# A change to a kernel

A Trainium2 kernel in raw Bass. Each change is traced through the code before it is run; then its result is given, and at the end why.

## The inputs

From the reference program:

~~~python
kernel_name = 'mk_adaln_ffn_d2_seqx_r4_f29fa9'
~~~

The reference program's inputs, by name, type and shape:

~~~text
x: float32 [8, 256, 1024]
condB_thresholds: float32 [8]
condB_deltas: float32 [8]
condB_zeropoints: float32 [8]
itok_B_0_2: int32 [8]
L0_ffn_router_w: float32 [4, 1024]
L0_ffn_A: float32 [4, 16, 1024]
L0_ffn_B: float32 [4, 1024, 16]
L1_cond_W: float32 [1024, 1024]
L1_cond_lora_A: float32 [5, 1024, 32]
L1_cond_lora_B_w: float32 [1024, 32]
L1_ffn_gate: float32 [8, 16]
L1_ffn_kernel: float32 [1024, 1024]
L1_ffn_bias: float32 [1024]
L1_ffn_lora_A: float32 [16, 32, 1024]
L1_ffn_lora_B: float32 [16, 1024, 32]
L1_ffn_lora_A_shared: float32 [32, 1024]
L1_ffn_lora_B_shared: float32 [1024, 32]
~~~

## The kernel

This version passes the check below.

~~~python
import numpy as np
import concourse.bass as bass
from concourse import mybir
F32 = mybir.dt.float32
F32R = mybir.dt.float32r
I16 = mybir.dt.int16
I32 = mybir.dt.int32
U8 = mybir.dt.uint8
ALU = mybir.AluOpType
ACT = mybir.ActivationFunctionType
AX = mybir.AxisListType.X
P = 128
BATCH = 8
TOK = 256
TT = TOK // P
D = 1024
KT = D // P
G = 8
E, R0 = 4, 16
ER = E * R0
RT = ER + E
R = 32
NL = 16
RG = P // NL
NG = R // RG
LAB = 5
HALF = D // 2
HALVES = 2
STEPS = HALVES * KT
BG = P // R
LEVELS = 63.0
TOP_K = 2.0
ZSLOTS = 3
LORA0 = 4.0
LORA1 = 0.5
def build(nc, a, out_t, itok):
    arena = [(nc.sbuf_base + 31) // 32 * 32]
    def place(name, shape, dt, at=None, after=0):
        size = int(np.prod(shape[1:])) * mybir.dt.size(dt)
        size = (size + 31) // 32 * 32
        if at is None:
            at = arena[0]
            arena[0] += size
        t = nc.alloc_sbuf_tensor_at(name, shape, dt, offset=at + after)
        return t[:], at
    p_hi, _ = place("p_hi", [P, HALVES, KT, HALF], F32R)
    p_lo, p_lo_at = place("p_lo", [P, HALVES, KT, HALF], F32R)
    p_hi_at = p_lo_at - HALVES * KT * HALF * 4
    half_bytes = KT * HALF * 4
    val, _ = place("val", [P, 3, KT, TOK], F32)
    absx, _ = place("absx", [P, KT, TOK], F32)
    level, _ = place("level", [P, 2, KT, TOK], I16)
    inside, _ = place("inside", [P, 2, KT, TOK], U8)
    xq, _ = place("xq", [P, 2, KT, TOK], F32)
    xbuf, xbuf_at = place("xbuf", [P, 2, KT, TOK], F32)
    x_hi, x_hi_at = place("x_hi", [P, 2, KT, TOK], F32R)
    x_lo, x_lo_at = place("x_lo", [P, 2, KT, TOK], F32R)
    ub, ub_at = place("ub", [P, 2, KT, 2 * R], F32)
    tb, tb_at = place("tb", [P, 2, D], F32)
    uall, _ = place("uall", [P, BATCH, KT, R], F32)
    ra, _ = place("ra", [P, KT, RT], F32)
    bet, bet_at = place("bet", [P, KT, 2 * ER], F32)
    mg, _ = place("mg", [P, TT, 2 * ER], F32)
    zt, zt_at = place("zt", [P, ZSLOTS, TOK], F32)
    ident, _ = place("ident", [P, P], F32R)
    bias, _ = place("bias", [P, KT], F32)
    par, _ = place("par", [P, 3, G], F32)
    thr, _ = place("thr", [P, G], F32)
    inv, _ = place("inv", [P, G], F32)
    shift, _ = place("shift", [P, G], F32)
    unshift, _ = place("unshift", [P, G], F32)
    width, _ = place("width", [P, G], F32)
    before, _ = place("before", [P, TT, E, E], F32)
    lg, _ = place("lg", [P, TT, E], F32)
    beats, _ = place("beats", [P, TT, E, E], F32)
    ties, _ = place("ties", [P, TT, E, E], F32)
    rank, _ = place("rank", [P, TT, E], F32)
    best, _ = place("best", [P, TT], F32)
    gap, _ = place("gap", [P, TT, E], F32)
    expo, _ = place("expo", [P, TT, E], F32)
    gates, _ = place("gates", [P, TT, E], F32)
    total, _ = place("total", [P, TT], F32)
    itok_sb, _ = place("itok_sb", [1, BATCH], I32)
    gate_rep, _ = place("gate_rep", [P, BATCH], F32)
    gsel, _ = place("gsel", [P, RG], F32)
    gmix, _ = place("gmix", [P, RG, BATCH], F32)
    la, _ = place("la", [P, NG, D], F32, p_hi_at)
    lb, _ = place("lb", [P, NG, D], F32, p_lo_at)
    kst, _ = place("kst", [P, KT, HALF], F32, p_hi_at, half_bytes)
    aefft, _ = place("aefft", [P, KT, BATCH * R], F32, p_lo_at, half_bytes)
    alt, _ = place("alt", [P, BATCH // BG, D], F32, p_lo_at, half_bytes + KT * BATCH * R * 4)
    kp_hi, _ = place("kp_hi", [P, KT, HALF], F32R, x_hi_at)
    kp_lo, _ = place("kp_lo", [P, KT, HALF], F32R, x_lo_at)
    w_bytes = KT * P * 4
    w_hi = [place(f"w_hi{i}", [P, KT, P], F32R, xbuf_at, 2 * i * w_bytes)[0] for i in range(2)]
    w_lo = [place(f"w_lo{i}", [P, KT, P], F32R, xbuf_at, (2 * i + 1) * w_bytes)[0] for i in range(2)]
    wst = [place(f"wst{i}", [P, KT, P], F32, at)[0] for i, at in enumerate((ub_at, bet_at))]
    ident_raw, _ = place("ident_raw", [P, P], F32, zt_at)
    tst, _ = place("tst", [P, 2, D], F32, tb_at)
    bw, bw_at = place("bw", [P, KT, P], F32)
    bu, _ = place("bu", [P, 2, 2 * R], F32, bw_at)
    cbd, _ = place("cbd", [P, BATCH // BG, P], F32, zt_at, TOK * 4)
    bdmask, _ = place("bdmask", [P, P], F32, zt_at, P * 4)
    bet_hi, _ = place("bet_hi", [P, KT, 2 * ER], F32R, xbuf_at, KT * TOK * 4)
    bet_lo, _ = place("bet_lo", [P, KT, 2 * ER], F32R, xbuf_at, KT * TOK * 4 + KT * 2 * ER * 4)
    assert arena[0] <= nc.sbuf_usable_end, (arena[0], nc.sbuf_usable_end)
    t_dram = nc.dram_tensor("t_dram", (R, BATCH, D), F32).ap()
    bank = [nc.alloc_psum_tensor(f"bank{i}", [P, HALF], F32)[:] for i in range(8)]
    obank, sbank = bank[0:4], bank[4:6]
    zbank, midbank = bank[6], bank[7]
    misc, cbank = zbank, midbank
    mgbank = midbank[:, HALF // 2:HALF]
    sem = nc.alloc_semaphore
    consts_in, lora_in, lb_in, shared_in, bw_in, itok_in, alt_in, ra_in = (
        sem(n) for n in ("consts_in", "lora_in", "lb_in", "shared_in", "bw_in", "itok_in", "alt_in", "ra_in"))
    xq_in = [sem("xq_in0"), sem("xq_in1")]
    k_in, w_in, bet_in = sem("k_in"), [sem("w_in0"), sem("w_in1")], sem("bet_in")
    par_in = sem("par_in")
    xbuf_in = [sem("xbuf_in0"), sem("xbuf_in1")]
    ub_in = [sem("ub_in0"), sem("ub_in1")]
    tb_in = [sem("tb_in0"), sem("tb_in1")]
    t_stored, v_moved = [sem("t_stored0"), sem("t_stored1")], sem("v_moved")
    out_stored = [sem("out_stored0"), sem("out_stored1")]
    ident_made = sem("ident_made")
    tables, table_step, gmix_made = sem("tables"), sem("table_step"), sem("gmix_made")
    afull, afree, tfull = sem("afull"), sem("afree"), sem("tfull")
    cfull, cbd_made = sem("cfull"), sem("cbd_made")
    vfull, v_made = sem("vfull"), sem("v_made")
    t_made = sem("t_made")
    kfull, k_sum, kp_hi_made, kp_lo_made = sem("kfull"), sem("k_sum"), sem("kp_hi_made"), sem("kp_lo_made")
    w_hi_made, w_lo_made = sem("w_hi_made"), sem("w_lo_made")
    ufull, u_made = sem("ufull"), sem("u_made")
    ofull, p_hi_made, ofree = sem("ofull"), sem("p_hi_made"), sem("ofree")
    abs_made, levels_made, raised = sem("abs_made"), sem("levels_made"), sem("raised")
    valued, masked, merged, q_made = sem("valued"), sem("masked"), sem("merged"), sem("q_made")
    mid_made, gate_step, gap_made, exp_made = sem("mid_made"), sem("gate_step"), sem("gap_made"), sem("exp_made")
    gates_made = sem("gates_made")
    mg_made, mgt_full, mgt_made = sem("mg_made"), sem("mgt_full"), sem("mgt_made")
    x_hi_made, x_lo_made = sem("x_hi_made"), sem("x_lo_made")
    bet_hi_made, bet_lo_made, bpfull, bp_made = sem("bet_hi_made"), sem("bet_lo_made"), sem("bpfull"), sem("bp_made")
    mg_zeroed = sem("mg_zeroed")
    bufull, bu_made = sem("bufull"), sem("bu_made")
    zfull, zt_made = sem("zfull"), sem("zt_made")
    XPARTS = 2
    XK = KT // XPARTS
    RING = len(obank)
    N_CONST = 6
    AHEAD = 10
    TAKEN = [2, 1, 2, 2, 1, 2, 2, 1, 2, 1, 0, 1, 1, 1, 0, 1, 2]
    ORDER = [(c, g) for c in range(BATCH) for g in range(G)]
    SLOTS = STEPS + BATCH * KT
    LAST = STEPS + (BATCH - 1) * KT - 2
    rest, room = len(ORDER) - AHEAD - sum(TAKEN), LAST + 1 - len(TAKEN)
    TAKEN += [(i + 1) * rest // room - i * rest // room for i in range(room)]
    TAKEN += [0] * (SLOTS - len(TAKEN))
    starts = [AHEAD + sum(TAKEN[:i]) for i in range(SLOTS + 1)]
    GROUPS = [ORDER[starts[i]:starts[i + 1]] for i in range(SLOTS)] + [[]]
    DONE = [max([-1] + [i for i in range(SLOTS) if (c, G - 1) in GROUPS[i]]) for c in range(BATCH)]
    MID = {d + 1: c for c, d in enumerate(DONE)}
    GATE = {d + 2: c for c, d in enumerate(DONE)}
    TURN = {d + 3: c for c, d in enumerate(DONE)}
    OUT = {d + 4 if c < ZSLOTS else max(d + 4, STEPS + (c - ZSLOTS + 1) * KT): c for c, d in enumerate(DONE)}
    XAT, ZAT = (3, 5), 5
    CLOSE = [0] * (BATCH - 1) + [3]
    def slot(b, j):
        return STEPS + b * KT + j
    def acc(c):
        return c % 2
    def turn(c, g):
        return acc(c) if g == 0 else 2 if g % 2 else 1 - acc(c)
    x_v = a["xt"].rearrange("(k p) t -> p k t", p=P)
    out_v = out_t.rearrange("(k p) t -> p k t", p=P)
    w_v = a["w"].rearrange("(o p) (i c) -> i p o c", p=P, c=P)
    k_v = a["k"].rearrange("(o p) (h c) -> h p o c", p=P, c=HALF)
    with nc.allow_non_contiguous_dma(reason="rows of 1 KB and small constants"), nc.Block() as block:
        @block.gpsimd
        def _(pool):
            for c in range(BATCH):
                if c >= 2:
                    pool.wait_ge(levels_made, (c - 1) * G)
                    pool.wait_ge(abs_made, c - 1)
                pool.dma_start(xq[:, c % 2], x_v[:, :, c * TOK:(c + 1) * TOK]).then_inc(xq_in[c % 2], 16)
        @block.sync
        def _(sp):
            sp.dma_start(par, a["par"]).then_inc(par_in, 16)
            sp.dma_start(tst[2 * R:3 * R, 0], a["as"]).then_inc(shared_in, 16)
            sp.dma_start(tst[2 * R:3 * R, 1], a["bst"]).then_inc(shared_in, 16)
            for dst, name in ((gate_rep, "gate_rep"), (gsel, "gsel"), (bdmask, "bdmask"), (ident_raw, "ident"),
                              (before, "before"), (bias, "bias")):
                sp.dma_start(dst, a[name]).then_inc(consts_in, 16)
            sp.dma_start(kst, k_v[0]).then_inc(k_in, 16)
            sp.dma_start(la, a["la"]).then_inc(lora_in, 16)
            sp.dma_start(itok_sb, itok).then_inc(itok_in, 16)
            sp.dma_start(bw, a["bw"]).then_inc(bw_in, 16)
            sp.dma_start(wst[0], w_v[0]).then_inc(w_in[0], 16)
            sp.dma_start(ra, a["ra"]).then_inc(ra_in, 16)
            sp.dma_start(lb, a["lb"]).then_inc(lb_in, 16)
            sp.wait_ge(itok_in, 16)
            label = [sp.value_load(itok_sb[0:1, b:b + 1], min_val=0, max_val=LAB - 1) for b in range(BATCH)]
            for b in range(BATCH):
                sp.dma_start(alt[b % BG * R:(b % BG + 1) * R, b // BG],
                             a["alt"][bass.ds(label[b], 1)].rearrange("o r i -> (o r) i")).then_inc(alt_in, 16)
            sp.dma_start(wst[1], w_v[1]).then_inc(w_in[1], 16)
            sp.wait_ge(kp_hi_made, KT)
            sp.wait_ge(kp_lo_made, KT)
            sp.wait_ge(vfull, 1)
            sp.dma_start(kst, k_v[1]).then_inc(k_in, 16)
            for g in range(NG):
                sp.wait_ge(t_made, 2 * (g + 1))
                sp.dma_start(t_dram[g * RG:(g + 1) * RG].rearrange("r b d -> (r b) d"), tst[0:2 * R, g % 2]).then_inc(t_stored[g % 2], 16)
            def adapters(b):
                s = b % 2
                sp.dma_start(ub[:, s, :, 0:R], uall[:, b]).then_inc(ub_in[s], 16)
                sp.dma_start(ub[:, s, :, R:2 * R], a["al"][bass.ds(label[b], 1)].rearrange("o p k r -> p (o k) r")).then_inc(ub_in[s], 16)
            def rows(b):
                sp.dma_start(tb[0:R, b % 2], t_dram[:, b]).then_inc(tb_in[b % 2], 16)
            for n in range(2, STEPS):
                sp.wait_ge(w_hi_made, n - 1)
                sp.wait_ge(w_lo_made, n - 1)
                sp.wait_ge(ufull, min(n - 1, KT))
                sp.dma_start(wst[n % 2], w_v[n % KT]).then_inc(w_in[n % 2], 16)
                if n == KT + 2:
                    for s in range(2):
                        sp.wait_ge(t_stored[s], 16 * NG // 2)
                    sp.wait_ge(kfull, HALVES * KT)
                    sp.wait_ge(v_made, HALVES)
                    for s in range(2):
                        sp.dma_start(tb[R:2 * R, s], tst[3 * R:4 * R, 0]).then_inc(v_moved, 16)
                        rows(s)
            sp.wait_ge(u_made, KT)
            for b in range(2):
                if b == 0:
                    sp.wait_ge(w_hi_made, STEPS - 1)
                    sp.wait_ge(w_lo_made, STEPS - 1)
                adapters(b)
            sp.wait_ge(w_hi_made, STEPS)
            sp.wait_ge(w_lo_made, STEPS)
            sp.dma_start(bet, a["bet"]).then_inc(bet_in, 16)
            sp.wait_ge(ofull, STEPS - 1)
            sp.dma_start(xbuf[:, 0], x_v[:, :, 0:TOK]).then_inc(xbuf_in[0], 16)
            sp.wait_ge(bpfull, HALVES)
            sp.dma_start(xbuf[:, 1], x_v[:, :, TOK:2 * TOK]).then_inc(xbuf_in[1], 16)
            for b in range(BATCH):
                for h in range(HALVES):
                    sp.wait_ge(ofree, STEPS + b * KT + (h + 1) * KT // 2)
                    half = slice(h * KT // 2, (h + 1) * KT // 2)
                    sp.dma_start(out_v[:, half, b * TOK:(b + 1) * TOK], xbuf[:, b % 2, half]).then_inc(out_stored[h], 16)
                    if b + 2 < BATCH:
                        if h == 0:
                            sp.wait_ge(zfull, b + 1)
                            adapters(b + 2)
                        else:
                            rows(b + 2)
                        sp.wait_ge(out_stored[h], 16 * (b + 1))
                        sp.dma_start(xbuf[:, b % 2, half], x_v[:, half, (b + 2) * TOK:(b + 3) * TOK]).then_inc(xbuf_in[b % 2], 16)
            for h in range(HALVES):
                sp.wait_ge(out_stored[h], 16 * BATCH)
        @block.scalar
        def _(act):
            def magnitude(c):
                if c:
                    act.wait_ge(q_made, c)
                nc.scalar.activation(absx, xq[:, c % 2], ACT.Abs).then_inc(abs_made, 1)
            def levels(c, g):
                if g == 0:
                    act.wait_ge(xq_in[c % 2], 16 * (c // 2 + 1))
                if c * G + g >= 2:
                    act.wait_ge(raised, c * G + g - 1)
                nc.scalar.activation(level[:, g % 2], xq[:, c % 2], ACT.Copy, scale=inv[:, g:g + 1]).then_inc(levels_made, 1)
            def raise_levels(c, g):
                act.wait_ge(levels_made, c * G + g + 1)
                if c and g == 2:
                    act.wait_ge(mid_made, c)
                elif g >= 3:
                    act.wait_ge(merged, c * (G - 1) + g - 2)
                elif c and g == 1:
                    act.wait_ge(merged, c * (G - 1))
                elif c and g == 0:
                    act.wait_ge(merged, c * (G - 1) - 1)
                nc.scalar.activation(val[:, turn(c, g)], level[:, g % 2], ACT.Relu, bias=shift[:, g:g + 1],
                                     scale=par[:, 1, g:g + 1]).then_inc(raised, 1)
            def quant(c, g):
                if c == 0 and g == 0:
                    levels(0, 0)
                    magnitude(0)
                if c and g == 1:
                    magnitude(c)
                if g + 1 < G:
                    levels(c, g + 1)
                elif c + 1 < BATCH:
                    levels(c + 1, 0)
                raise_levels(c, g)
            def weight_hi(n):
                act.wait_ge(w_in[n % 2], 16 * (n // 2 + 1))
                if n >= 2:
                    act.wait_ge(ofull, n - 1)
                nc.scalar.activation(w_hi[n % 2], wst[n % 2], ACT.Copy).then_inc(w_hi_made, 1)
            def kp_split(h):
                for o in range(KT):
                    act.wait_ge(k_sum, h * KT + o + 1)
                    if h == 1 and o == 0:
                        act.wait_ge(ofull, KT)
                    nc.scalar.activation(kp_hi[:, o], kst[:, o], ACT.Copy).then_inc(kp_hi_made, 1)
            def v_rows(h):
                act.wait_ge(vfull, h + 1)
                nc.scalar.activation(tst[3 * R:4 * R, 0, h * HALF:(h + 1) * HALF], misc[3 * R:4 * R], ACT.Copy,
                                     scale=LORA1).then_inc(v_made, 1)
            def gate_exp(c):
                act.wait_ge(gap_made, c + 1)
                nc.scalar.activation(expo, gap, ACT.Exp).then_inc(exp_made, 1)
            def gated_out(c):
                act.wait_ge(mgt_full, c + 1)
                if c >= ZSLOTS:
                    act.wait_ge(ofull, STEPS + (c - ZSLOTS + 1) * KT)
                nc.scalar.activation(zt[2 * R:P, c % ZSLOTS], mgbank[ER:2 * ER, 0:TOK], ACT.Copy).then_inc(mgt_made, 1)
            def gated_steps(k):
                if k in OUT:
                    gated_out(OUT[k])
                if k in GATE:
                    gate_exp(GATE[k])
            def x_part(c, p):
                act.wait_ge(xbuf_in[c % 2], 16 + 32 * (c // 2))
                act.wait_ge(ofull, STEPS + max(c - 1, 0) * KT)
                part = slice(p * XK, (p + 1) * XK)
                nc.scalar.activation(x_hi[:, c % 2, part], xbuf[:, c % 2, part], ACT.Copy).then_inc(x_hi_made, 1)
            def bu_out(c):
                act.wait_ge(bufull, c + 1)
                if c >= 2:
                    act.wait_ge(zfull, c - 1)
                nc.scalar.activation(bu[2 * R:P, c % 2], zbank[ER:2 * ER, TOK:TOK + 2 * R], ACT.Copy).then_inc(bu_made, 1)
            def bp_out(s):
                for h in range(HALVES):
                    act.wait_ge(bpfull, h + 1)
                    act.wait_ge(v_moved, 32)
                    nc.scalar.activation(tb[2 * R:P, s, h * HALF:(h + 1) * HALF], sbank[h][ER:2 * ER], ACT.Copy).then_inc(bp_made, 1)
            def rows_out(n):
                g, h = divmod(n, HALVES)
                act.wait_ge(tfull, n + 1)
                if g >= 2 and h == 0:
                    act.wait_ge(t_stored[g % 2], 16 * (g // 2))
                nc.scalar.activation(tst[0:2 * R, g % 2, h * HALF:(h + 1) * HALF], obank[n % RING][0:2 * R],
                                     ACT.Copy).then_inc(t_made, 1)
            act.wait_ge(tables, 1)
            quant(*ORDER[0])
            quant(*ORDER[1])
            kp_split(0)
            weight_hi(0)
            act.wait_ge(consts_in, 16 * N_CONST)
            nc.scalar.activation(ident, ident_raw, ACT.Copy).then_inc(ident_made, 1)
            quant(*ORDER[2])
            for m in range(KT // 2):
                act.wait_ge(afull, m + 1)
                for i in range(2):
                    last = nc.scalar.activation(
                        aefft[:, 2 * m + i].rearrange("p (b g r) -> p b g r", b=BATCH, g=NG),
                        obank[m][:, i * BATCH * R:(i + 1) * BATCH * R].rearrange("p (g r b) -> p b g r", g=NG, b=BATCH), ACT.Copy)
                last.then_inc(afree, 1)
                if m % 2:
                    quant(*ORDER[3 + m // 2])
            quant(*ORDER[5])
            for n in range(NG * HALVES):
                rows_out(n)
                if n % 2:
                    quant(*ORDER[6 + n // 2])
            v_rows(0)
            for c, g in GROUPS[0]:
                quant(c, g)
            def p_out(n):
                act.wait_ge(ofull, n + 1)
                h, i = divmod(n, KT)
                nc.scalar.activation(p_hi[:, h, i], obank[n % RING], ACT.Copy).then_inc(p_hi_made, 1)
            for n in range(STEPS):
                if n == KT:
                    kp_split(1)
                if n + 1 < STEPS:
                    weight_hi(n + 1)
                if n < KT:
                    act.wait_ge(ufull, n + 1)
                    nc.scalar.activation(uall[:, :, n], sbank[n % 2][:, 0:BATCH * R].rearrange("p (b r) -> p b r", b=BATCH),
                                         ACT.Copy).then_inc(u_made, 1)
                if n:
                    p_out(n - 1)
                if n == KT:
                    v_rows(1)
                for c, g in GROUPS[n + 1]:
                    quant(c, g)
                gated_steps(n)
            act.wait_ge(ofull, STEPS)
            act.wait_ge(bet_in, 16)
            nc.scalar.activation(bet_hi, bet, ACT.Copy).then_inc(bet_hi_made, 1)
            p_out(STEPS - 1)
            bu_out(0)
            for p in range(XPARTS):
                x_part(0, p)
            bp_out(0)
            def takes(b, j):
                closed = [[], list(range(CLOSE[b] + 1))] + [[m] for m in range(CLOSE[b] + 1, KT)]
                closed = [[]] * CLOSE[b] + closed
                return closed[j] if j + 1 < KT else closed[KT - 1] + closed[KT]
            for b in range(BATCH):
                for j in range(KT):
                    if j == CLOSE[b]:
                        act.wait_ge(zfull, b + 1)
                        if b >= ZSLOTS:
                            act.wait_ge(ofull, STEPS + (b - ZSLOTS + 1) * KT)
                        nc.scalar.activation(zt[0:2 * R, b % ZSLOTS], zbank[0:2 * R, 0:TOK], ACT.Copy).then_inc(zt_made, 1)
                    if b == 0 and j == 1:
                        bp_out(1)
                    for c, g in GROUPS[slot(b, j) + 1]:
                        quant(c, g)
                    for m in takes(b, j):
                        act.wait_ge(ofull, STEPS + b * KT + m + 1)
                        nc.scalar.activation(xbuf[:, b % 2, m], obank[m % RING][:, 0:TOK], ACT.Identity,
                                             bias=bias[:, m:m + 1]).then_inc(ofree, 1)
                    gated_steps(slot(b, j))
                    if b + 1 < BATCH and j in XAT:
                        x_part(b + 1, XAT.index(j))
                    if b + 1 < BATCH and j == ZAT:
                        bu_out(b + 1)
        @block.vector
        def _(dve):
            def value(c, g):
                dve.wait_ge(raised, c * G + g + 1)
                v = val[:, turn(c, g)]
                nc.vector.tensor_scalar(v, v, width[:, g:g + 1], unshift[:, g:g + 1], ALU.min, ALU.add).then_inc(valued, 1)
            def mask(c, g):
                if g == 1:
                    dve.wait_ge(abs_made, c + 1)
                    if c:
                        dve.wait_ge(merged, c * (G - 1))
                elif g >= 3:
                    dve.wait_ge(merged, c * (G - 1) + g - 2)
                nc.vector.tensor_scalar(inside[:, g % 2], absx, thr[:, g - 1:g], None, ALU.is_le).then_inc(masked, 1)
            def merge(c, g):
                dve.wait_ge(valued, c * G + g + 1)
                dve.wait_ge(masked, c * (G - 1) + g)
                if g >= 2:
                    dve.wait_ge(merged, c * (G - 1) + g - 1)
                nc.vector.copy_predicated(val[:, acc(c)], inside[:, g % 2], val[:, turn(c, g)]).then_inc(merged, 1)
            def finish(c):
                dve.wait_ge(merged, (c + 1) * (G - 1))
                nc.vector.scalar_tensor_tensor(val[:, acc(c)], absx, thr[:, G - 1:G], val[:, acc(c)],
                                               ALU.is_gt, ALU.mult).then_inc(q_made, 1)
            def quant(c, g):
                value(c, g)
                if g == 1:
                    mask(c, 1)
                if g and g + 1 < G:
                    mask(c, g + 1)
                if g:
                    merge(c, g)
                if g + 1 == G:
                    finish(c)
            def weight_lo(n):
                dve.wait_ge(w_hi_made, n + 1)
                if n >= 2:
                    dve.wait_ge(ofull, n - 1)
                nc.vector.tensor_tensor(w_lo[n % 2], wst[n % 2], w_hi[n % 2].bitcast(F32), ALU.subtract).then_inc(w_lo_made, 1)
            def k_add(h, o):
                dve.wait_ge(k_in, 16 * (h + 1))
                dve.wait_ge(kfull, h * KT + o + 1)
                update = zbank if h else sbank[o % 2]
                nc.vector.tensor_tensor(kst[:, o], update, kst[:, o], ALU.add).then_inc(k_sum, 1)
            def kp_lo_part(h):
                for o in range(KT):
                    dve.wait_ge(kp_hi_made, h * KT + o + 1)
                    nc.vector.tensor_tensor(kp_lo[:, o], kst[:, o], kp_hi[:, o].bitcast(F32), ALU.subtract).then_inc(kp_lo_made, 1)
            dve.wait_ge(par_in, 16)
            nc.vector.max(thr, par[:, 0])
            nc.vector.reciprocal(inv, par[:, 1])
            nc.vector.tensor_scalar(width, par[:, 1], LEVELS, None, ALU.mult)
            nc.vector.tensor_tensor(shift, par[:, 1], par[:, 2], ALU.mult).then_inc(table_step, 1)
            dve.wait_ge(table_step, 1)
            nc.vector.tensor_scalar(unshift, shift, -1.0, None, ALU.mult).then_inc(tables, 1)
            dve.wait_ge(consts_in, 16 * N_CONST)
            nc.vector.tensor_tensor(gmix, gate_rep.unsqueeze(1).to_broadcast([P, RG, BATCH]),
                                    gsel.unsqueeze(2).to_broadcast([P, RG, BATCH]), ALU.mult).then_inc(gmix_made, 1)
            nc.vector.memset(mg[:, :, 0:ER], 0.0).then_inc(mg_zeroed, 1)
            GATE_STEPS = 10
            def gate(c):
                done = [0]
                def then(ins):
                    done[0] += 1
                    ins.then_inc(gate_step, 1)
                    dve.wait_ge(gate_step, c * GATE_STEPS + done[0])
                mid = midbank[:, 0:TT * RT].rearrange("p (t m) -> p t m", t=TT)
                dve.wait_ge(mid_made, c + 1)
                then(nc.vector.tensor_copy(lg, mid[:, :, ER:RT]))
                then(nc.vector.reduce_max(best, lg, AX))
                nc.vector.tensor_tensor(gap, lg, best.unsqueeze(2).to_broadcast([P, TT, E]), ALU.subtract).then_inc(gap_made, 1)
                mine = lg.unsqueeze(3).to_broadcast([P, TT, E, E])
                other = lg.unsqueeze(2).to_broadcast([P, TT, E, E])
                then(nc.vector.tensor_tensor(ties, other, mine, ALU.is_equal))
                then(nc.vector.tensor_tensor(ties, ties, before, ALU.mult))
                then(nc.vector.tensor_tensor(beats, other, mine, ALU.is_gt))
                then(nc.vector.tensor_tensor(beats, beats, ties, ALU.add))
                then(nc.vector.reduce_sum(rank, beats, AX))
                dve.wait_ge(exp_made, c + 1)
                then(nc.vector.scalar_tensor_tensor(gates, rank, TOP_K, expo, ALU.is_lt, ALU.mult))
                then(nc.vector.reduce_sum(total, gates, AX))
                then(nc.vector.reciprocal(total, total))
                nc.vector.scalar_tensor_tensor(gates, gates, LORA0, total.unsqueeze(2).to_broadcast([P, TT, E]),
                                               ALU.mult, ALU.mult).then_inc(gates_made, 1)
                dve.wait_ge(gates_made, c + 1)
                nc.vector.tensor_tensor(mg[:, :, ER:2 * ER].rearrange("p t (e r) -> p t e r", e=E), mid[:, :, 0:ER].rearrange("p t (e r) -> p t e r", e=E),
                                        gates.unsqueeze(3).to_broadcast([P, TT, E, R0]), ALU.mult).then_inc(mg_made, 1)
            def x_part(c, p):
                dve.wait_ge(x_hi_made, c * XPARTS + p + 1)
                part = slice(p * XK, (p + 1) * XK)
                nc.vector.tensor_tensor(x_lo[:, c % 2, part], xbuf[:, c % 2, part], x_hi[:, c % 2, part].bitcast(F32),
                                        ALU.subtract).then_inc(x_lo_made, 1)
            quant(*ORDER[0])
            for o in range(KT):
                k_add(0, o)
            kp_lo_part(0)
            weight_lo(0)
            for i in range(1, 6):
                quant(*ORDER[i])
            dve.wait_ge(cfull, 1)
            for q in range(BATCH // BG):
                last = nc.vector.scalar_tensor_tensor(cbd[:, q], cbank[:, q * P:(q + 1) * P], LORA1, bdmask, ALU.mult, ALU.mult)
            last.then_inc(cbd_made, 1)
            for i in range(6, AHEAD):
                quant(*ORDER[i])
            def p_out(n):
                dve.wait_ge(p_hi_made, n + 1)
                h, i = divmod(n, KT)
                nc.vector.tensor_tensor(p_lo[:, h, i], obank[n % RING], p_hi[:, h, i].bitcast(F32), ALU.subtract).then_inc(ofree, 1)
            for n in range(STEPS):
                if 0 < n <= KT:
                    k_add(1, n - 1)
                if n == KT:
                    kp_lo_part(1)
                if n + 1 < STEPS:
                    weight_lo(n + 1)
                if n:
                    p_out(n - 1)
                for c, g in GROUPS[n]:
                    quant(c, g)
                if n in GATE:
                    gate(GATE[n])
            dve.wait_ge(bet_hi_made, 1)
            nc.vector.tensor_tensor(bet_lo, bet, bet_hi.bitcast(F32), ALU.subtract).then_inc(bet_lo_made, 1)
            p_out(STEPS - 1)
            for p in range(XPARTS):
                x_part(0, p)
            for b in range(BATCH):
                for j in range(KT):
                    for c, g in GROUPS[slot(b, j)]:
                        quant(c, g)
                    if slot(b, j) in GATE:
                        gate(GATE[slot(b, j)])
                    if b + 1 < BATCH and j - 1 in XAT:
                        x_part(b + 1, XAT.index(j - 1))
        @block.tensor
        def _(pe):
            mm = nc.tensor.matmul
            gm = gmix.rearrange("p r b -> p (r b)")
            pe.wait_ge(gmix_made, 1)
            def k_update(h, o):
                if h:
                    pe.wait_ge(k_in, 32)
                    pe.wait_ge(v_made, 1)
                    pe.wait_ge(k_sum, KT + o)
                elif o >= 2:
                    pe.wait_ge(k_sum, o - 1)
                mm(zbank if h else sbank[o % 2], tst[2 * R:3 * R, 0, o * P:(o + 1) * P], tst[2 * R:3 * R, 1, h * HALF:(h + 1) * HALF],
                   start=True, stop=True).then_inc(kfull, 1)
            def v_product(h):
                pe.wait_ge(k_sum, (h + 1) * KT)
                if h == 0:
                    pe.wait_ge(bw_in, 16)
                else:
                    pe.wait_ge(v_made, 1)
                for o in range(KT):
                    last = mm(misc, bw[:, o], kst[:, o], start=o == 0, stop=o == KT - 1)
                last.then_inc(vfull, 1)
            pe.wait_ge(shared_in, 32)
            pe.wait_ge(k_in, 16)
            for o in range(KT):
                k_update(0, o)
            pe.wait_ge(lora_in, 16)
            for o in range(KT):
                at = o % 2 * BATCH * R
                for g in range(NG):
                    last = mm(obank[o // 2][:, at + g * BATCH * RG:at + (g + 1) * BATCH * RG], la[:, g, o * P:(o + 1) * P], gm,
                              start=True, stop=True)
                if o % 2:
                    last.then_inc(afull, 1)
            v_product(0)
            pe.wait_ge(bw_in, 16)
            pe.wait_ge(afree, KT // 2)
            for o in range(KT):
                last = mm(cbank[:, 0:BATCH * R], bw[:, o], aefft[:, o], start=o == 0, stop=o == KT - 1)
            last.then_inc(cfull, 1)
            pe.wait_ge(lb_in, 16)
            for n in range(NG * HALVES):
                g, h = divmod(n, HALVES)
                if n >= RING:
                    pe.wait_ge(t_made, n - RING + 1)
                mm(obank[n % RING][0:2 * R], gm, lb[:, g, h * HALF:(h + 1) * HALF], start=True, stop=True).then_inc(tfull, 1)
            def mid(c):
                pe.wait_ge(q_made, c + 1)
                pe.wait_ge(ra_in, 16)
                if c:
                    pe.wait_ge(mgt_made, c)
                for t in range(TT):
                    for k in range(KT):
                        last = mm(midbank[:, t * RT:(t + 1) * RT], val[:, acc(c), k, t * P:(t + 1) * P], ra[:, k],
                                  start=k == 0, stop=k == KT - 1)
                last.then_inc(mid_made, 1)
            def gated_turn(c):
                pe.wait_ge(mg_made, c + 1)
                if c == 0:
                    pe.wait_ge(mg_zeroed, 1)
                for t in range(TT):
                    last = mm(mgbank[:, t * P:(t + 1) * P], mg[:, t], ident.bitcast(F32), start=True, stop=True)
                last.then_inc(mgt_full, 1)
            def z_begin(c):
                t = c % 2
                pe.wait_ge(ub_in[t], 32 * (c // 2 + 1))
                pe.wait_ge(bet_in, 16)
                if c:
                    pe.wait_ge(zt_made, c)
                    pe.wait_ge(bu_made, c)
                for k in range(KT):
                    last = mm(zbank[:, TOK:TOK + 2 * R], bet[:, k], ub[:, t, k], start=k == 0, stop=k == KT - 1)
                last.then_inc(bufull, 1)
                pe.wait_ge(xbuf_in[t], 16 + 32 * (c // 2))
                for k in range(KT):
                    mm(zbank[0:2 * R, 0:TOK], ub[:, t, k], xbuf[:, t, k], start=k == 0, stop=False)
            def z_end(c):
                pe.wait_ge(bu_made, c + 1)
                pe.wait_ge(mgt_made, c + 1)
                mm(zbank[0:2 * R, 0:TOK], bu[2 * R:P, c % 2], zt[2 * R:P, c % ZSLOTS], start=False, stop=True).then_inc(zfull, 1)
            pe.wait_ge(ident_made, 1)
            pe.wait_ge(alt_in, 16 * BATCH)
            pe.wait_ge(cbd_made, 1)
            for n in range(STEPS):
                h, i = divmod(n, KT)
                if h == 0:
                    pe.wait_ge(w_in[n % 2], 16 * (n // 2 + 1))
                    if i < 2:
                        pe.wait_ge(k_sum, KT - 1 + i)
                    else:
                        pe.wait_ge(u_made, i - 1)
                    for o in range(KT):
                        mm(sbank[i % 2][:, 0:BATCH * R], wst[n % 2][:, o], aefft[:, o], start=o == 0, stop=False)
                    for q in range(BATCH // BG):
                        last = mm(sbank[i % 2][:, q * P:(q + 1) * P], alt[:, q, i * P:(i + 1) * P], cbd[:, q],
                                  start=False, stop=q == BATCH // BG - 1)
                    last.then_inc(ufull, 1)
                pe.wait_ge(w_lo_made, n + 1)
                if n < RING:
                    pe.wait_ge(t_made, NG * HALVES - RING + 1 + n)
                else:
                    pe.wait_ge(ofree, n - RING + 1)
                for o in range(KT):
                    if i == 0:
                        pe.wait_ge(kp_lo_made, h * KT + o + 1)
                    mm(obank[n % RING], w_hi[n % 2][:, o], kp_hi[:, o], start=o == 0, stop=False)
                    mm(obank[n % RING], w_hi[n % 2][:, o], kp_lo[:, o], start=False, stop=False)
                    if o == 0 and i * P // HALF == h:
                        mm(obank[n % RING][:, i * P % HALF:i * P % HALF + P], ident, ident, start=False, stop=False)
                    last = mm(obank[n % RING], w_lo[n % 2][:, o], kp_hi[:, o], start=False, stop=o == KT - 1)
                last.then_inc(ofull, 1)
                if h == 0:
                    k_update(1, i)
                if n == KT - 1:
                    v_product(1)
                if n in MID:
                    mid(MID[n])
                if n in TURN:
                    gated_turn(TURN[n])
            z_begin(0)
            pe.wait_ge(bet_lo_made, 1)
            pe.wait_ge(k_sum, HALVES * KT)
            for h in range(HALVES):
                for k in range(KT):
                    pe.wait_ge(ofree, h * KT + k + 1)
                    mm(sbank[h], bet_hi[:, k], p_hi[:, h, k], start=k == 0, stop=False)
                    mm(sbank[h], bet_hi[:, k], p_lo[:, h, k], start=False, stop=False)
                    last = mm(sbank[h], bet_lo[:, k], p_hi[:, h, k], start=False, stop=k == KT - 1)
                last.then_inc(bpfull, 1)
            z_end(0)
            for b in range(BATCH):
                s = b % 2
                pe.wait_ge(x_lo_made, (b + 1) * XPARTS)
                for j in range(KT):
                    h, at = j // (KT // 2), j % (KT // 2) * P
                    pe.wait_ge(ofree, STEPS + b * KT + j - RING + 1)
                    o = obank[j % RING][:, 0:TOK]
                    for k in range(KT):
                        mm(o, p_hi[:, h, k, at:at + P], x_hi[:, s, k], start=k == 0, stop=False)
                        mm(o, p_hi[:, h, k, at:at + P], x_lo[:, s, k], start=False, stop=False)
                        mm(o, p_lo[:, h, k, at:at + P], x_hi[:, s, k], start=False, stop=False)
                    if j == CLOSE[b]:
                        if b:
                            z_end(b)
                        pe.wait_ge(zt_made, b + 1)
                        pe.wait_ge(tb_in[s], 16 * (b // 2 + 1))
                        pe.wait_ge(v_moved, 32)
                        pe.wait_ge(bp_made, HALVES * min(b + 1, 2))
                    for m in range(CLOSE[b] + 1) if j == CLOSE[b] else [j] if j > CLOSE[b] else []:
                        mm(obank[m % RING][:, 0:TOK], tb[:, s, m * P:(m + 1) * P], zt[:, b % ZSLOTS], start=False, stop=True).then_inc(ofull, 1)
                    if slot(b, j) in MID:
                        mid(MID[slot(b, j)])
                    if slot(b, j) in TURN:
                        gated_turn(TURN[slot(b, j)])
                    if b + 1 < BATCH and j == ZAT:
                        z_begin(b + 1)
def kernel(**inputs):
    import concourse.bacc as bacc
    from concourse.bass_utils import run_bass_kernel_spmd
    v = {k: np.asarray(x) for k, x in inputs.items()}
    c = np.ascontiguousarray
    i4, i16 = np.arange(E), np.arange(P)
    before = np.broadcast_to((i4[None, :] < i4[:, None]).astype(np.float32), (P, TT, E, E))
    arrays = {
        "xt": c(v["x"].reshape(BATCH * TOK, D).T),
        "par": c(np.broadcast_to(np.stack([v["condB_thresholds"], v["condB_deltas"], v["condB_zeropoints"]]), (P, 3, G))),
        "ra": c(np.concatenate([v["L0_ffn_A"].reshape(ER, D), v["L0_ffn_router_w"]]).reshape(RT, KT, P).transpose(2, 1, 0)),
        "bet": c(np.tile(v["L0_ffn_B"].reshape(E, KT, P, R0).transpose(2, 1, 0, 3).reshape(P, KT, ER), (1, 1, 2))),
        "w": c(v["L1_cond_W"]),
        "k": c(v["L1_ffn_kernel"]),
        "as": c(v["L1_ffn_lora_A_shared"]),
        "bst": c(v["L1_ffn_lora_B_shared"].T),
        "la": c(v["L1_ffn_lora_A"].transpose(1, 0, 2).reshape(NG, P, D).transpose(1, 0, 2)),
        "lb": c(v["L1_ffn_lora_B"].transpose(2, 0, 1).reshape(NG, P, D).transpose(1, 0, 2)),
        "gate_rep": c(np.tile(v["L1_ffn_gate"].T, (RG, 1))),
        "bw": c(np.tile(v["L1_cond_lora_B_w"].reshape(KT, P, R).transpose(1, 0, 2), (1, 1, BG))),
        "al": c(v["L1_cond_lora_A"].reshape(LAB, KT, P, R).transpose(0, 2, 1, 3)),
        "alt": c(v["L1_cond_lora_A"].transpose(0, 2, 1)),
        "bias": c(v["L1_ffn_bias"].reshape(KT, P).T),
        "gsel": (i16[:, None] // NL == np.arange(RG)[None, :]).astype(np.float32),
        "bdmask": (i16[:, None] // R == i16[None, :] // R).astype(np.float32),
        "ident": np.eye(P, dtype=np.float32),
        "before": c(before),
        "itok": c(v["itok_B_0_2"].reshape(1, BATCH)),
    }
    nc = bacc.Bacc("TRN2", target_bir_lowering=False, num_devices=1)
    aps = {k: nc.dram_tensor(f"{k}_in", x.shape, mybir.dt.from_np(x.dtype), kind="ExternalInput").ap() for k, x in arrays.items()}
    out_t = nc.dram_tensor("out_t", (D, BATCH * TOK), F32, kind="ExternalOutput").ap()
    itok = aps.pop("itok")
    build(nc, aps, out_t, itok)
    r = run_bass_kernel_spmd(nc, [{f"{k}_in": x for k, x in arrays.items()}], core_ids=[0])
    return c(r.results[0]["out_t"].T).reshape(BATCH, TOK, D)
~~~

## The check

Each version is built for the chip and then run in the instruction-level simulator with its race detector on. The run must end, and the outputs must be finite and agree with the reference within bounds. A version can fail by a data race, a semaphore race, a deadlock, NaN or inf, wrong values, a read of memory that it has not written, or a refusal by the build. The simulator fills memory that was never written with NaN and refuses most reads of bytes that still belong to an earlier tile.

## Change 1, to the kernel above

~~~diff
--- before.py
+++ after.py
@@ -106,7 +106,7 @@
     assert arena[0] <= nc.sbuf_usable_end, (arena[0], nc.sbuf_usable_end)
     t_dram = nc.dram_tensor("t_dram", (R, BATCH, D), F32).ap()
     bank = [nc.alloc_psum_tensor(f"bank{i}", [P, HALF], F32)[:] for i in range(8)]
-    obank, sbank = bank[0:4], bank[4:6]
+    obank, sbank, cols = bank[0:4], bank[4:6], bank[0:6]
     zbank, midbank = bank[6], bank[7]
     misc, cbank = zbank, midbank
     mgbank = midbank[:, HALF // 2:HALF]
@@ -144,12 +144,13 @@
     XPARTS = 2
     XK = KT // XPARTS
     RING = len(obank)
+    CRING = len(cols)
     N_CONST = 6
     AHEAD = 10
     TAKEN = [2, 1, 2, 2, 1, 2, 2, 1, 2, 1, 0, 1, 1, 1, 0, 1, 2]
     ORDER = [(c, g) for c in range(BATCH) for g in range(G)]
     SLOTS = STEPS + BATCH * KT
-    LAST = STEPS + (BATCH - 1) * KT - 2
+    LAST = STEPS + BATCH * KT - 8
     rest, room = len(ORDER) - AHEAD - sum(TAKEN), LAST + 1 - len(TAKEN)
     TAKEN += [(i + 1) * rest // room - i * rest // room for i in range(room)]
     TAKEN += [0] * (SLOTS - len(TAKEN))
@@ -157,11 +158,15 @@
     GROUPS = [ORDER[starts[i]:starts[i + 1]] for i in range(SLOTS)] + [[]]
     DONE = [max([-1] + [i for i in range(SLOTS) if (c, G - 1) in GROUPS[i]]) for c in range(BATCH)]
     MID = {d + 1: c for c, d in enumerate(DONE)}
-    GATE = {d + 2: c for c, d in enumerate(DONE)}
-    TURN = {d + 3: c for c, d in enumerate(DONE)}
-    OUT = {d + 4 if c < ZSLOTS else max(d + 4, STEPS + (c - ZSLOTS + 1) * KT): c for c, d in enumerate(DONE)}
+    RANK = {d + 2: c for c, d in enumerate(DONE)}
+    GATE = {d + 3: c for c, d in enumerate(DONE)}
+    TURN = {d + 4: c for c, d in enumerate(DONE)}
+    OUT = {d + 5 if c < ZSLOTS else max(d + 5, STEPS + (c - ZSLOTS + 1) * KT): c for c, d in enumerate(DONE)}
     XAT, ZAT = (3, 5), 5
-    CLOSE = [0] * (BATCH - 1) + [3]
+    CLOSE = [0] * (BATCH - 1) + [5]
+    ZOUT = [b * KT + (CLOSE[b] + 1 if CLOSE[b] else 0) for b in range(BATCH)]
+    LAG = 2
+    TAKE = [max(q + LAG, ZOUT[q // KT]) for q in range(BATCH * KT)]
     def slot(b, j):
         return STEPS + b * KT + j
     def acc(c):
@@ -316,8 +321,8 @@
             def gated_steps(k):
                 if k in OUT:
                     gated_out(OUT[k])
-                if k in GATE:
-                    gate_exp(GATE[k])
+                if k in RANK:
+                    gate_exp(RANK[k])
             def x_part(c, p):
                 act.wait_ge(xbuf_in[c % 2], 16 + 32 * (c // 2))
                 act.wait_ge(ofull, STEPS + max(c - 1, 0) * KT)
@@ -393,30 +398,29 @@
             for p in range(XPARTS):
                 x_part(0, p)
             bp_out(0)
-            def takes(b, j):
-                closed = [[], list(range(CLOSE[b] + 1))] + [[m] for m in range(CLOSE[b] + 1, KT)]
-                closed = [[]] * CLOSE[b] + closed
-                return closed[j] if j + 1 < KT else closed[KT - 1] + closed[KT]
-            for b in range(BATCH):
-                for j in range(KT):
-                    if j == CLOSE[b]:
-                        act.wait_ge(zfull, b + 1)
-                        if b >= ZSLOTS:
-                            act.wait_ge(ofull, STEPS + (b - ZSLOTS + 1) * KT)
-                        nc.scalar.activation(zt[0:2 * R, b % ZSLOTS], zbank[0:2 * R, 0:TOK], ACT.Copy).then_inc(zt_made, 1)
-                    if b == 0 and j == 1:
-                        bp_out(1)
+            for q in range(BATCH * KT + LAG):
+                b, j = divmod(q, KT)
+                if q in ZOUT:
+                    z = ZOUT.index(q)
+                    act.wait_ge(zfull, z + 1)
+                    if z >= ZSLOTS:
+                        act.wait_ge(ofull, STEPS + (z - ZSLOTS + 1) * KT)
+                    nc.scalar.activation(zt[0:2 * R, z % ZSLOTS], zbank[0:2 * R, 0:TOK], ACT.Copy).then_inc(zt_made, 1)
+                if q == 1:
+                    bp_out(1)
+                if b < BATCH:
                     for c, g in GROUPS[slot(b, j) + 1]:
                         quant(c, g)
-                    for m in takes(b, j):
-                        act.wait_ge(ofull, STEPS + b * KT + m + 1)
-                        nc.scalar.activation(xbuf[:, b % 2, m], obank[m % RING][:, 0:TOK], ACT.Identity,
-                                             bias=bias[:, m:m + 1]).then_inc(ofree, 1)
-                    gated_steps(slot(b, j))
-                    if b + 1 < BATCH and j in XAT:
-                        x_part(b + 1, XAT.index(j))
-                    if b + 1 < BATCH and j == ZAT:
-                        bu_out(b + 1)
+                for m in range(BATCH * KT):
+                    if TAKE[m] == q:
+                        act.wait_ge(ofull, STEPS + m + 1)
+                        nc.scalar.activation(xbuf[:, m // KT % 2, m % KT], cols[m % CRING][:, 0:TOK], ACT.Identity,
+                                             bias=bias[:, m % KT:m % KT + 1]).then_inc(ofree, 1)
+                gated_steps(slot(b, j))
+                if b + 1 < BATCH and j in XAT:
+                    x_part(b + 1, XAT.index(j))
+                if b + 1 < BATCH and j == ZAT:
+                    bu_out(b + 1)
         @block.vector
         def _(dve):
             def value(c, g):
@@ -477,28 +481,30 @@
                                     gsel.unsqueeze(2).to_broadcast([P, RG, BATCH]), ALU.mult).then_inc(gmix_made, 1)
             nc.vector.memset(mg[:, :, 0:ER], 0.0).then_inc(mg_zeroed, 1)
             GATE_STEPS = 10
-            def gate(c):
-                done = [0]
-                def then(ins):
-                    done[0] += 1
-                    ins.then_inc(gate_step, 1)
-                    dve.wait_ge(gate_step, c * GATE_STEPS + done[0])
+            def then(ins, n):
+                ins.then_inc(gate_step, 1)
+                dve.wait_ge(gate_step, n)
+            def order(c):
+                n = c * GATE_STEPS
                 mid = midbank[:, 0:TT * RT].rearrange("p (t m) -> p t m", t=TT)
                 dve.wait_ge(mid_made, c + 1)
-                then(nc.vector.tensor_copy(lg, mid[:, :, ER:RT]))
-                then(nc.vector.reduce_max(best, lg, AX))
+                then(nc.vector.tensor_copy(lg, mid[:, :, ER:RT]), n + 1)
+                then(nc.vector.reduce_max(best, lg, AX), n + 2)
                 nc.vector.tensor_tensor(gap, lg, best.unsqueeze(2).to_broadcast([P, TT, E]), ALU.subtract).then_inc(gap_made, 1)
                 mine = lg.unsqueeze(3).to_broadcast([P, TT, E, E])
                 other = lg.unsqueeze(2).to_broadcast([P, TT, E, E])
-                then(nc.vector.tensor_tensor(ties, other, mine, ALU.is_equal))
-                then(nc.vector.tensor_tensor(ties, ties, before, ALU.mult))
-                then(nc.vector.tensor_tensor(beats, other, mine, ALU.is_gt))
-                then(nc.vector.tensor_tensor(beats, beats, ties, ALU.add))
-                then(nc.vector.reduce_sum(rank, beats, AX))
+                then(nc.vector.tensor_tensor(ties, other, mine, ALU.is_equal), n + 3)
+                then(nc.vector.tensor_tensor(ties, ties, before, ALU.mult), n + 4)
+                then(nc.vector.tensor_tensor(beats, other, mine, ALU.is_gt), n + 5)
+                then(nc.vector.tensor_tensor(beats, beats, ties, ALU.add), n + 6)
+                then(nc.vector.reduce_sum(rank, beats, AX), n + 7)
+            def gate(c):
+                n = c * GATE_STEPS
+                mid = midbank[:, 0:TT * RT].rearrange("p (t m) -> p t m", t=TT)
                 dve.wait_ge(exp_made, c + 1)
-                then(nc.vector.scalar_tensor_tensor(gates, rank, TOP_K, expo, ALU.is_lt, ALU.mult))
-                then(nc.vector.reduce_sum(total, gates, AX))
-                then(nc.vector.reciprocal(total, total))
+                then(nc.vector.scalar_tensor_tensor(gates, rank, TOP_K, expo, ALU.is_lt, ALU.mult), n + 8)
+                then(nc.vector.reduce_sum(total, gates, AX), n + 9)
+                then(nc.vector.reciprocal(total, total), n + 10)
                 nc.vector.scalar_tensor_tensor(gates, gates, LORA0, total.unsqueeze(2).to_broadcast([P, TT, E]),
                                                ALU.mult, ALU.mult).then_inc(gates_made, 1)
                 dve.wait_ge(gates_made, c + 1)
@@ -522,6 +528,11 @@
             last.then_inc(cbd_made, 1)
             for i in range(6, AHEAD):
                 quant(*ORDER[i])
+            def ranks(k):
+                if k in RANK:
+                    order(RANK[k])
+                if k in GATE:
+                    gate(GATE[k])
             def p_out(n):
                 dve.wait_ge(p_hi_made, n + 1)
                 h, i = divmod(n, KT)
@@ -537,8 +548,7 @@
                     p_out(n - 1)
                 for c, g in GROUPS[n]:
                     quant(c, g)
-                if n in GATE:
-                    gate(GATE[n])
+                ranks(n)
             dve.wait_ge(bet_hi_made, 1)
             nc.vector.tensor_tensor(bet_lo, bet, bet_hi.bitcast(F32), ALU.subtract).then_inc(bet_lo_made, 1)
             p_out(STEPS - 1)
@@ -548,8 +558,7 @@
                 for j in range(KT):
                     for c, g in GROUPS[slot(b, j)]:
                         quant(c, g)
-                    if slot(b, j) in GATE:
-                        gate(GATE[slot(b, j)])
+                    ranks(slot(b, j))
                     if b + 1 < BATCH and j - 1 in XAT:
                         x_part(b + 1, XAT.index(j - 1))
         @block.tensor
@@ -688,27 +697,35 @@
                 pe.wait_ge(x_lo_made, (b + 1) * XPARTS)
                 for j in range(KT):
                     h, at = j // (KT // 2), j % (KT // 2) * P
-                    pe.wait_ge(ofree, STEPS + b * KT + j - RING + 1)
-                    o = obank[j % RING][:, 0:TOK]
+                    q = b * KT + j
+                    if q < RING:
+                        pe.wait_ge(ofree, STEPS)
+                    elif q < CRING:
+                        pe.wait_ge(bp_made, 2 * HALVES)
+                    else:
+                        pe.wait_ge(ofree, STEPS + q - CRING + 1)
+                    o = cols[q % CRING][:, 0:TOK]
                     for k in range(KT):
                         mm(o, p_hi[:, h, k, at:at + P], x_hi[:, s, k], start=k == 0, stop=False)
                         mm(o, p_hi[:, h, k, at:at + P], x_lo[:, s, k], start=False, stop=False)
                         mm(o, p_lo[:, h, k, at:at + P], x_hi[:, s, k], start=False, stop=False)
                     if j == CLOSE[b]:
-                        if b:
+                        if j:
                             z_end(b)
                         pe.wait_ge(zt_made, b + 1)
                         pe.wait_ge(tb_in[s], 16 * (b // 2 + 1))
                         pe.wait_ge(v_moved, 32)
                         pe.wait_ge(bp_made, HALVES * min(b + 1, 2))
                     for m in range(CLOSE[b] + 1) if j == CLOSE[b] else [j] if j > CLOSE[b] else []:
-                        mm(obank[m % RING][:, 0:TOK], tb[:, s, m * P:(m + 1) * P], zt[:, b % ZSLOTS], start=False, stop=True).then_inc(ofull, 1)
+                        mm(cols[(b * KT + m) % CRING][:, 0:TOK], tb[:, s, m * P:(m + 1) * P], zt[:, b % ZSLOTS], start=False, stop=True).then_inc(ofull, 1)
                     if slot(b, j) in MID:
                         mid(MID[slot(b, j)])
                     if slot(b, j) in TURN:
                         gated_turn(TURN[slot(b, j)])
                     if b + 1 < BATCH and j == ZAT:
                         z_begin(b + 1)
+                if b + 1 < BATCH and CLOSE[b + 1] == 0:
+                    z_end(b + 1)
 def kernel(**inputs):
     import concourse.bacc as bacc
     from concourse.bass_utils import run_bass_kernel_spmd
~~~

### Trace

1. The hunks in order.
 - `cols = bank[0:6]` joins `obank` and `sbank` (banks 0 to 5) in one ring; `CRING` is 6.
 - `LAST` goes from STEPS+(BATCH-1)*KT-2 = 70 to 16+64-8 = 72, which respreads the tail of `TAKEN`.
 - `RANK` is added at d+2; `GATE` moves to d+3, `TURN` to d+4 and `OUT` to d+5. `MID` stays at d+1. `CLOSE[7]` becomes 5; `ZOUT`, `LAG` and `TAKE` are new.
 - ACT: `gate_exp` is keyed by `RANK`. The output loop runs flat over q in 0..65 and touches `zt`, `cols`, `xbuf` and `ofree`.
 - DVE: `gate` is split into `order` and `gate`, and `ranks(k)` calls both.
 - PE: new waits for `cols`, the closing matmul goes to `cols`, and `z_end(b+1)` moves to the end of block b.

2. Schedule numbers. The first 17 entries of `TAKEN` sum to 22, so rest = 64-10-22 = 32 and room = 73-17 = 56. `starts` begins 10, 12, 13, 15, 17, 18, 20, 22, 23, 25. From slot 17 on, the cumulative count is 32 + floor(4i/7).
 - DONE[0]: (0,7) is index 7, below AHEAD = 10, so it is in no group and the value is -1.
 - DONE[1]: index 15 lies in GROUPS[3] = ORDER[15:17], giving 3.
 - DONE[2] = 8 (index 23), DONE[3] = 16, DONE[4] = 30, DONE[5] = 44, DONE[6] = 58, DONE[7] = 72.
 - MID keys are 0, 4, 9, 17, 31, 45, 59, 73. OUT keys are 4, 8, 13, 24, 35, 49, 63, 77.

3. The ring of six banks. For q = 0..3, `pe.wait_ge(ofree, STEPS)` covers the `p_out` reads by DVE of banks 0 to 3. For q = 4, 5, the wait `bp_made >= 4` needs both `bp_out(0)` and `bp_out(1)`, the last reads of `sbank`. ACT runs `bp_out(1)` at q == 1, before any take (TAKE[0] = 2) and before any wait on PE's q = 4, so it is reachable. For q = 6, `ofree >= STEPS+1` means take 0 of bank 0 is done. A middle trip, q = 30, waits STEPS+25, hence take 24, and both are bank 0. This closes.

4. Does the last block, closing at j = 5, starve? Columns 56 to 61 fill six distinct banks. PE at q = 61 waits `ofree >= STEPS+56`, and TAKE[55] = 57. `z_end(7)` needs `mgt_made >= 8`; OUT[7] = 77 is ACT's q = 61, and no take precedes it there (TAKE[56..60] = 62). ACT at q = 62 waits `zfull >= 8`, which PE gives at q = 61. TAKE[63] = 65 is inside the range of 66. The tail is sound.

5. `z_end(b+1)` at the end of block b needs `mgt_made >= b+2`, so OUT[b+1] must come before ACT reaches q = 8(b+1). The tightest is c = 6: key 63 is q = 47, one step before ZOUT[6] = 48. It fits. The condition `if j:` inside the block selects only b = 7, so each block has exactly one `z_end`; block 0's is before the loop.

6. DVE split. `order` increments `gate_step` 7 times and `gate` 3 times, ten per c. `order(c+1)` follows `gate(c)`: RANK keys 1, 5, 10, 18, 32 and GATE keys 2, 6, 11, 19, 33 alternate. `then(ins, n)` therefore gets the right counts. `rank` and `expo` live across one slot with no other writer. This closes.

7. Does the later `OUT` still precede what depends on it? `mid(c)` has `if c: pe.wait_ge(mgt_made, c)`. For c = 1 the PE key is MID[4], so at the end of n = 4 PE waits for `mgt_made >= 1`. The sole increment that can supply it is `gated_out(0)`, now at OUT[0] = -1+5 = 4, inside ACT's `gated_steps(4)`.

8. What precedes `gated_steps(4)` on ACT? The loop body runs `weight_hi(5)` (`ofull >= 4`, from n = 3), the `uall` copy (`ufull >= 5`, from PE's start of n = 4) and `p_out(3)`. All of these are met. Then comes `for c, g in GROUPS[n + 1]: quant(c, g)` with GROUPS[5] = ORDER[18:20] = (2,2), (2,3).

9. `quant(2, 2)` calls `levels(2, 3)` and then `raise_levels(2, 2)`. There `if c and g == 2: act.wait_ge(mid_made, c)` asks for `mid_made >= 2`. `mid_made` rises once per `mid`, so the second increment is that of `mid(1)`, the very matmul group of step 7. The wait protects `val[:, acc(1)]`, which turn (2,2) overwrites: `turn(2,2)` is 1 - acc(2) = 1.

10. The cycle: PE at n = 4 in `mid(1)` waits `mgt_made >= 1`. ACT at n = 4 in `raise_levels(2, 2)` waits `mid_made >= 2`, and `gated_out(0)` stands behind it in the same instruction stream. The Trainium skill's architecture page gives each engine its own instruction stream and program counter, with semaphores as the only link, so ACT cannot reach the later instruction first.

11. Can another increment break it? `mgt_made` is incremented only in `gated_out`, and `mid_made` only in `mid`. `mid(0)` at n = 0 gives 1. PE cannot skip `mid(1)`. With the former keys OUT[0] was 3, so `gated_out(0)` ran in ACT's n = 3 trip, fed by `gated_turn(0)` at n = 2, ahead of `quant(2, 2)`. The shift by one slot removes that margin.

12. The same pair elsewhere: `mid(2)` at n = 9 needs OUT[1] = 8, which ACT reaches at n = 8 after GROUPS[9] = index 25 only. Index 26 = (3,2), which needs `mid_made >= 3`, comes later. That one holds, so c = 0 is the first and decisive failure.

13. Weighing: the ring, the last block and the gate split all close. The cycle between `mgt_made` and `mid_made` depends on no timing and arises in step n = 4, long before the new output loop. DVE, SP and the rest then stall behind it. The forecast is a deadlock on every schedule.

Verdict before the run: it deadlocks (chance of passing: 2 in 100).

### Result

The version deadlocked.

~~~text
DeadlockException: Deadlock detected!
simulate(): machine quiescent with 42 timeline(s) still parked — deadlock:
  core 0 I-121: parked on SemWait { wait: SyncWait { sync_type: semaphore, id: 150, ant_name: Some("levels_made"), wait_mode: sem_ge_imm, wait_value: Some(24), wait_reg: None }, receive_overhead_ns: 8 }
  core 0 I-1460: parked on SemWait { wait: SyncWait { sync_type: semaphore, id: 142, ant_name: Some("w_hi_made"), wait_mode: sem_ge_imm, wait_value: Some(7), wait_reg: None }, receive_overhead_ns: 11 }
  core 0 I-2432: parked on SemWait { wait: SyncWait { sync_type: semaphore, id: 163, ant_name: Some("mgt_made"), wait_mode: sem_ge_imm, wait_value: Some(1), wait_reg: None }, receive_overhead_ns: 29 }
[cut]
~~~

## Trying a fix

Step 10 found this cycle. The printed `mgt_made` wait for 1 is PE's in `mid(1)`; the `w_hi_made` wait for 7 is DVE's `weight_lo(6)`, and `levels_made` for 24 is Pool's at c = 4. ACT's `mid_made` wait likely stands in the cut part.

~~~diff
--- before.py
+++ after.py
@@ -162,5 +162,5 @@
     GATE = {d + 3: c for c, d in enumerate(DONE)}
     TURN = {d + 4: c for c, d in enumerate(DONE)}
-    OUT = {d + 5 if c < ZSLOTS else max(d + 5, STEPS + (c - ZSLOTS + 1) * KT): c for c, d in enumerate(DONE)}
+    OUT = {d + 4 + (c > 0) if c < ZSLOTS else max(d + 5, STEPS + (c - ZSLOTS + 1) * KT): c for c, d in enumerate(DONE)}
     XAT, ZAT = (3, 5), 5
     CLOSE = [0] * (BATCH - 1) + [5]
~~~

`gated_out(0)` moves to slot 3, before ACT reaches `quant(2, 2)`. Its input comes from `gated_turn(0)` at PE's n = 3, fed by DVE's `gate(0)` at n = 2 and `gate_exp(0)` at n = 1; none needs ACT beyond its n = 3 work. The new risk is that ACT and PE now meet in one slot. The other OUT keys stay and precede their `mid` waits. A hidden fault in the six-bank ring remains possible, though its counts close. Chance of passing: 90 in 100.

The patched version passed the check.

The pass confirms that the cycle is gone and that no second fault shows behind it in the simulator; the patched version was not run on a chip. The patch cures the fault. It gives up the one-slot gap between `gated_turn(0)` and `gated_out(0)`, both now at slot 3; the other OUT keys keep the values that the change gave them. ACT's `mid_made` wait is not among the printed lines, but the code places it: DVE waits for `w_hi_made` 7, so ACT had issued `weight_hi(5)` and not reached `weight_hi(6)`, and between those two the wait in `raise_levels(2, 2)` needs PE's `mid(1)`.

## Why change 1 failed

A wait can pass only if the increment it needs does not stand, in its own engine's stream, behind a wait that needs the waiting instruction or one behind it. The rule comes from the code's waits plus the Trainium skill's architecture page: separate instruction streams that synchronize only through semaphores. By it a chip would hang too (not run). Before the change, `OUT[0]` = 3 put `gated_out(0)` one trip before (2,2).

The trace in hindsight. Steps 7 to 10 decided it, and their numbers recount. The failing run stopped before the output loop, so it tested none of steps 3 to 5. The patched version's pass supports them in the simulator. Step 12 also recounts: OUT[1] = 8 precedes index 26 at ACT's n = 10, so c = 0 alone closes the cycle, and moving that one key was enough.

To carry over. When a software-pipeline stage is moved one slot later, place its increment in its engine's own instruction order, and check whether any wait in front of it, in the same trip or an earlier one, depends on the instruction that needs that increment or on one behind that instruction.
